# Attention, layer norm and routed expert block with final layer norm

A Trainium2 kernel in raw Bass, and a series of changes to it. Each change is traced through the code, then its result is given.

The kernel runs attention over eight batches, a layer norm and a router that scatters token rows by expert, then an expert loop over 128 slots, then a tail that sums, normalises and stores the output. Each engine has its own program, and `attention_loop`, `slot_loop` and `pair_loop` keep the engines in step through counted semaphores. In the expert loop PE does the matmuls, ACT the Silu and most bank copies, DVE the products and the copy into `eaT`, and the pool queue sends the results out. In the tail a pair p of token tiles alternates over `par`: SP loads the expert rows, DVE reduces tile 2p, PE sums tile 2p + 1 into `S_BANK[par]`, and ACT applies the normalisation into `f_out[par]`. `f_stat` counts seven per pair, `f_root` two and `f_fin` five, while `f_done` and `out_stored` guard the reuse of buffers.

## The inputs

The reference program's inputs, by name, type and shape:

~~~text
L0_attn_x: float32 [8, 256, 256]
L0_attn_Wq: float32 [256, 256]
L0_attn_Wk: float32 [64, 256]
L0_attn_Wv: float32 [64, 256]
L0_attn_Wo: float32 [256, 256]
L0_ffn_gate_w: float32 [32, 256]
L0_ffn_w11: float32 [32, 128, 256]
L0_ffn_w33: float32 [32, 128, 256]
L0_ffn_w22: float32 [32, 256, 128]
L0_ffn_sw1: float32 [256, 256]
L0_ffn_sw2: float32 [256, 256]
L0_ffn_sw3: float32 [256, 256]
~~~

## The kernel

This version passes the check below. Parts that the changes do not touch are left out, as marked.

~~~python
from contextlib import ExitStack
import concourse.bass as bass
from concourse import mybir
F32 = mybir.dt.float32
F32R = mybir.dt.float32r
BF16 = mybir.dt.bfloat16
I32 = mybir.dt.int32
U32 = mybir.dt.uint32
ALU = mybir.AluOpType
ACT = mybir.ActivationFunctionType
AX = mybir.AxisListType
P = 128
BATCH, SEQ, DIM = 8, 256, 256
TOKENS = BATCH * SEQ
TILES = TOKENS // P
KC = DIM // P
HEADS, GROUPS, HD = 16, 4, 16
REP = HEADS // GROUPS
PAIRS = HEADS // 2
QSCALE = 0.25
EXPERTS, INTER = 32, 128
RGROUPS, TOPG, TOPK = 8, 4, 6
ROUTE_SCALE = 2.5
EPS = 1e-5
ROW = DIM + 2
REGION = TOKENS + P
SLOTS = TOKENS * TOPK // P + EXPERTS
NO_ROW = 1 << 20
LN_STEPS = 10
GATE_STEPS = 24
F_STATS = 7
W_LOADED = 16 * 10
SET_UP = 9
BIG = 3.0e38
UNROLL = 8
C_ID, C_TRI, C_IOTA, C_REG, C_SLOT, C_END = 0, 128, 256, 288, 320, 321
def need(eng, semaphore, value):
    if not isinstance(value, int) or value > 0:
        eng.wait_ge(semaphore, value)
def need_apart(eng, semaphore, value, passed):
    need(eng, semaphore, value)
    if not isinstance(value, int):
        eng.sem_inc(passed, 1)
class Turn:
    def __init__(self, eng, turn, slot=None):
        keep = (lambda v: v) if isinstance(turn, int) else eng.snap
        self.turn, self.slot = turn, slot
        self.first = isinstance(turn, int) and turn == 0
        self.counts = {-1: turn, 0: keep(turn + 1), 1: keep(turn + 2)}
        self.counts16 = {d: keep(16 * self.counts[d]) for d in (-1, 0, 1)}
    def exists(self, k, ahead):
        at = self.slot if self.slot is not None else (k if self.first else UNROLL + k)
        return 0 <= at + ahead < SLOTS
    def wait(self, eng, semaphores, k, ahead, by=1, again=0):
        at = k + ahead
        d = at // UNROLL + again
        if d < -1:
            raise ValueError("not held in a register")
        need(eng, semaphores[at % UNROLL], (self.counts16 if by == 16 else self.counts)[d])
def build(nc, xT, x, wq, wk, wv, wo, bias, consts, gate_w, w13, w2, sw1, sw3, sw2, out):
    ctx, early = ExitStack(), ExitStack()
    with ctx:
        def sb(name, shape, dt=F32, where=ctx):
            return where.enter_context(nc.sbuf_tensor(name, shape, dt))
        def sem(name):
            return ctx.enter_context(nc.semaphore(name))
        def sems(name):
            return [sem(f"{name}{k}") for k in range(UNROLL)]
        def dram(name, shape, dt=F32):
            return nc.dram_tensor(name, shape, dt, kind="Internal").ap()
# ... lines 71 to 110 left out
        top_inv = sb("top_inv", [P, 2])
        weight = sb("weight", [P, 2, TOPK])
        onehot = sb("onehot", [P, 2, TOPK, EXPERTS])
        picked = sb("picked", [P, 2, TOPK, EXPERTS])
        chosen = sb("chosen", [P, 2, EXPERTS], BF16)
        seen = [[sb(f"seen{i}{j}", [P, EXPERTS], BF16) for j in range(2)] for i in range(2)]
        rank = sb("rank", [P, 2, TOPK])
        position = sb("position", [P, 2, TOPK], I32)
        cnt_i = sb("cnt_i", [P, EXPERTS], I32)
        cnt_s = sb("cnt_s", [P, EXPERTS], I32)
# ... lines 121 to 128 left out
        bias_sb = sb("bias_sb", [P, HEADS, SEQ], F32, early)
        wq_sb = sb("wq_sb", [P, KC, DIM], F32, early)
        wk_sb = sb("wk_sb", [P, KC, GROUPS * HD], F32, early)
        wv_sb = sb("wv_sb", [P, KC, P], F32, early)
        xt = [sb(f"xt{i}", [P, KC, SEQ], F32, early) for i in range(2)]
        xn = [sb(f"xn{i}", [P, 2, DIM], F32, early) for i in range(2)]
        q_hi = sb("q_hi", [P, 2, SEQ], F32R, early)
# ... lines 136 to 138 left out
        q_pack = [sb(f"q_pack{i}", [P, PAIRS, SEQ], F32R, early) for i in range(2)]
        k_pack = [sb(f"k_pack{i}", [P, GROUPS, 2, SEQ], F32R, early) for i in range(2)]
        v_sb = [sb(f"v_sb{i}", [P, 2, P], F32, early) for i in range(2)]
        s_neg = [sb(f"s_neg{i}", [P, 2, SEQ], F32, early) for i in range(4)]
        m_neg = sb("m_neg", [P, 4, 2], F32, early)
        probs = [[sb(f"probs{i}{q}", [P, REP, (q + 1) * P], F32, early) for q in range(2)] for i in range(2)]
        pT0 = [sb(f"pT0_{i}", [P, REP, SEQ], F32, early) for i in range(2)]
        pT1 = [sb(f"pT1_{i}", [P, REP, P], F32, early) for i in range(2)]
        l_inv = sb("l_inv", [P, SEQ], F32, early)
        early.close()
        late = ctx
        out_t = out.rearrange("b s d -> (b s) d").rearrange("(t p) d -> t p d", p=P)
        expert_w = sb("expert_w", [P, TILES * TOPK * DIM], F32, late)
        w13_sb = expert_w[:, 0:EXPERTS * KC * 2 * INTER].rearrange("p (e c n) -> p e c n", e=EXPERTS, c=KC)
        w2_sb = expert_w[:, EXPERTS * KC * 2 * INTER:].rearrange("p (e n) -> p e n", e=EXPERTS)
        sh_g = [sb(f"sh_g{m}", [P, 512], F32, late) for m in range(2)]
        sh_a = [sb(f"sh_a{m}", [P, 512], F32, late) for m in range(2)]
        xg = [sb(f"xg{i}", [P, ROW], F32, late) for i in range(UNROLL)]
        xgT = [sb(f"xgT{i}", [P, KC, P], F32, late) for i in range(4)]
        eg = [sb(f"eg{i}", [P, INTER], F32, late) for i in range(4)]
        ea = [sb(f"ea{i}", [P, INTER], F32, late) for i in range(2)]
        eaT = [sb(f"eaT{i}", [P, INTER], F32, late) for i in range(2)]
        rows_y = expert_w[:].rearrange("p (t n) -> p t n", t=TILES)
        f_out = [resid, x1[0]]
        f_resid = x1[1][:]
        y_sum = x1T[0][:, 0, :]
        f_bn = sb("f_bn", [P, 2, 2, 6])
        f_mv = sb("f_mv", [P, 2, 2, 2])
        f_small = sb("f_small", [P, 2, 8, 2])
        ey = [rows[:, k // 4, k % 4, 0:DIM] for k in range(UNROLL)]
        bank = [ctx.enter_context(nc.psum_tensor(f"bank{i}", [P, 512], F32)) for i in range(8)]
        S_BANK, T_BANK, O_BANK, L_BANK, KV_BANK, Q_BANK = bank[0:2], bank[2:4], bank[4], bank[5], bank[6], bank[7]
        w_loaded = sem("w_loaded")
        late_loaded = sem("late_loaded")
        xt_loaded = [sem(f"xt_loaded{i}") for i in range(2)]
        xn_loaded = [sem(f"xn_loaded{i}") for i in range(2)]
        set_up = sem("set_up")
        pool_set_up = sem("pool_set_up")
# ... lines 177 to 197 left out
        ea_turned, ea_copied, e_down = sems("ea_turned"), sems("ea_copied"), sems("e_down")
        ey_ready, ey_sent = sems("ey_ready"), sems("ey_sent")
        y_loaded = [sem(f"y_loaded{i}") for i in range(4)]
        f_summed, f_stat, f_root, f_fin, f_half, f_done = (
            sem("f_summed"), sem("f_stat"), sem("f_root"), sem("f_fin"), sem("f_half"), sem("f_done"))
        out_stored = [sem(f"out_stored{i}") for i in range(2)]
        block = ctx.enter_context(nc.Block())
        def attention_loop(eng, body):
            body(0, 0, 0, post=False, nxt=True)
            with eng.Fori(0, (BATCH - 2) // 2) as i:
                body(2 * i + 1, 1, i, post=True, nxt=True)
                body(2 * i + 2, 0, i + 1, post=True, nxt=True)
            body(BATCH - 1, 1, (BATCH - 1) // 2, post=True, nxt=False)
        def slot_loop(eng, step):
            for k in range(UNROLL):
                step(k, Turn(eng, 0))
            with eng.Fori(1, SLOTS // UNROLL - 1) as i:
                turn = Turn(eng, i)
                for k in range(UNROLL):
                    step(k, turn)
            for s in range(SLOTS - UNROLL, SLOTS + 2):
                step(s % UNROLL, Turn(eng, s // UNROLL, s))
        def pair_loop(eng, body):
            body(0, 0, 0)
            with eng.Fori(0, (TILES // 2 - 2) // 2) as i:
                body(2 * i + 1, 1, i)
                body(2 * i + 2, 0, i + 1)
            body(TILES // 2 - 1, 1, TILES // 4 - 1)
        @block.sync
        def _(sp):
# ... lines 228 to 230 left out
            def load_xt(b, par):
                need(sp, kv_projected, b - 1)
                sp.dma_start(xt[par][:], xT[:, bass.ds(b * SEQ, SEQ)].rearrange("(c p) t -> p c t", p=P)
                             ).then_inc(xt_loaded[par], 16)
            def load_xn(b, par):
                need(sp, ln_step, LN_STEPS * (b - 2) + 1)
                sp.dma_start(xn[par][:], x[bass.ds(b * SEQ, SEQ), :].rearrange("(t p) d -> p t d", p=P)
                             ).then_inc(xn_loaded[par], 16)
            def pack(b, par, h):
# ... lines 240 to 253 left out
                need(sp, scores_ready, 16 * (b - 1))
                src = q_scratch.rearrange("(i a) c d t -> a (c d) i t", a=2)
                for a in range(2):
                    for c1 in range(2):
                        r = 64 * a + 32 * c1
                        sp.dma_start(q_pack[par][r:r + 32].bitcast(F32), src[a]).then_inc(qk_packed[par], 16)
                ksrc = k_scratch.rearrange("g c d t -> (c d) g t")
                sp.wait_ge(set_up, SET_UP)
# ... lines 262 to 276 left out
            def keep_x1t(b, par):
                sp.wait_ge(x1t_copied, b + 1)
                sp.dma_start(x1T_all[:, :, bass.ds(b * SEQ, SEQ)], x1T[par][:]).then_inc(x1t_kept, 16)
            def body(b, par, h, post, nxt):
                if nxt:
                    if post:
                        load_xt(b + 1, 1 - par)
                    pack(b + 1, 1 - par, h + par)
                if post:
                    keep_x1t(b - 1, 1 - par)
                    if nxt:
                        load_xn(b + 1, 1 - par)
            attention_loop(sp, body)
            sp.wait_ge(ln_step, LN_STEPS * (BATCH - 1) + 1)
            sp.wait_ge(pv_done, 4 * BATCH)
            for c in range(4):
                e = slice(8 * c, 8 * c + 8)
                sp.dma_start(w13_sb[:, e], w13[:, e]).then_inc(late_loaded, 16)
            sp.dma_start(w2_sb, w2).then_inc(late_loaded, 16)
            keep_x1t(BATCH - 1, 1)
            sp.wait_ge(fin_step, 2)
            sp.wait_ge(pool_set_up, 4)
            with sp.Fori(0, EXPERTS) as e:
                at = sp.value_load(tail_at[0:1, bass.ds(e, 1)], min_val=0, max_val=EXPERTS * REGION)
                sp.dma_start(routed[bass.ds(at, P), :], empty[:]).then_inc(tails_written, 16)
            sp.dma_start(routed[EXPERTS * REGION:EXPERTS * REGION + P, :], empty[:]).then_inc(tails_written, 16)
            sp.wait_ge(tails_written, 16 * (EXPERTS + 1))
            sp.wait_ge(scattered, 16 * 2 * TOPK * BATCH)
            sp.wait_ge(fin_step, 15)
            def load_slot(s, k, turn):
                at = sp.value_load(slot_tab[0:1, 0, bass.ds(s, 1)], min_val=0, max_val=EXPERTS * REGION)
                if turn is not None:
                    sp.wait_ge(ey_sent[k], turn)
                sp.dma_start(xg[k][:], routed[bass.ds(at, P), :]).then_inc(xg_loaded[k], 16)
            sp.wait_ge(sh_added, 16)
            for k in range(UNROLL):
                load_slot(k, k, None)
            with sp.Fori(1, SLOTS // UNROLL) as i:
                sent = sp.snap(16 * i)
                for k in range(UNROLL):
                    load_slot(UNROLL * i + k, k, sent)
            for k in range(UNROLL):
                sp.wait_ge(ey_sent[k], 16 * SLOTS // UNROLL)
            y_view = expert_out.rearrange("(t p j) d -> t p (j d)", p=P, j=TOPK)
            def load_y(p, par, h):
                for t in range(2):
                    need(sp, y_loaded[2 * par + t], 16 * h)
                    sp.dma_start(rows_y[:, bass.ds(2 * p + t, 1), :].rearrange("p a n -> p (a n)"),
                                 y_view[bass.ds(2 * p + t, 1)].rearrange("a p n -> (a p) n")
                                 ).then_inc(y_loaded[2 * par + t], 16)
            def store(p, par):
                sp.wait_ge(f_half, p + 1)
                sp.wait_ge(f_done, p + 1)
                sp.dma_start(out_t[bass.ds(2 * p, 2)].rearrange("t p d -> p t d"), f_out[par][:]
                             ).then_inc(out_stored[par], 16)
            for p in range(4):
                load_y(p, p % 2, p // 2)
            with sp.Fori(0, TILES // 4 - 2) as i:
                store(2 * i, 0)
                load_y(2 * i + 4, 0, i + 2)
                store(2 * i + 1, 1)
                load_y(2 * i + 5, 1, i + 2)
            for p in range(TILES // 2 - 4, TILES // 2):
                store(p, p % 2)
            for k in range(2):
                sp.wait_ge(out_stored[k], 16 * TILES // 4)
        @block.tensor
        def _(pe):
            pe.wait_ge(w_loaded, W_LOADED)
            def project_q(b, par, h):
                pe.wait_ge(xt_loaded[par], 16 * (h + 1))
                need(pe, q_lo_ready, b)
                need(pe, x1t_copied, b - 2)
                for m in range(2):
                    for c in range(KC):
                        last = pe.matmul(Q_BANK[:, SEQ * m:SEQ * m + SEQ], wq_sb[:, c, P * m:P * m + P],
                                         xt[par][:, c, :], start=(c == 0), stop=(c == KC - 1))
                last.then_inc(q_projected, 1)
            def project_kv(b, par):
                need(pe, picks, 2 * (b - 2))
                for c in range(KC):
                    pe.matmul(KV_BANK[0:GROUPS * HD, 0:SEQ], wk_sb[:, c, :], xt[par][:, c, :],
                              start=(c == 0), stop=(c == KC - 1))
                for t in range(2):
                    for c in range(KC):
                        last = pe.matmul(KV_BANK[:, SEQ + P * t:SEQ + P * t + P], xt[par][:, c, P * t:P * t + P],
                                         wv_sb[:, c, :], start=(c == 0), stop=(c == KC - 1))
                last.then_inc(kv_projected, 1)
            def scores(b, par, h, g, u):
                pair, qb = u // 2, u % 2
                unit = 16 * b + 4 * g + u
                if g == 0 and u == 0:
                    pe.wait_ge(qk_packed[par], 96 * (h + 1))
                need(pe, biased, 2 * (unit - 2) + 2)
                n = (qb + 1) * P
                pe.matmul(S_BANK[qb][:, 0:2 * n], q_pack[par][:, 2 * g + pair, P * qb:P * qb + P],
                          k_pack[par][:, g, :, 0:n], start=True, stop=True).then_inc(scores_ready, 1)
            def turn_probs(b, g, j):
                n = 12 * b + 3 * g + j
# ... lines 376 to 388 left out
            def values(b, par, g):
                pe.wait_ge(pt_copied, 12 * b + 3 * g + 3)
                if g == 0:
                    pe.wait_ge(v_copied, b + 1)
                need(pe, normed, 4 * b + g)
                for bank_, lhs in ((O_BANK, v_sb[par]), (L_BANK, None)):
                    for kb, pT in ((0, pT0[g % 2]), (1, pT1[g % 2])):
                        for r in range(REP):
                            w = ones32[:] if lhs is None else lhs[:, kb, 32 * g:32 * g + 32]
                            last = pe.matmul(bank_[32 * r:32 * r + 32, P * kb:SEQ], w, pT[:, r, :],
                                             start=(kb == 0), stop=(kb == 1), skip_group_check=True)
                last.then_inc(pv_done, 1)
            def project_out(b, par):
                pe.wait_ge(normed, 4 * b + 4)
                pe.wait_ge(k_lo_ready, min(b + 3, BATCH) if isinstance(b, int) else b + 3)
                pe.wait_ge(v_copied, min(b + 3, BATCH) if isinstance(b, int) else b + 3)
                for t in range(2):
                    for g in range(GROUPS):
                        last = pe.matmul(KV_BANK[:, DIM * t:DIM * t + DIM], attn_T[par][:, g, P * t:P * t + P],
                                         wo_sb[:, g, :], start=(g == 0), stop=(g == GROUPS - 1))
                last.then_inc(wo_done, 1)
            def turn_x1(b, par):
                pe.wait_ge(x1_ready, 2 * b + 2)
                pe.wait_ge(q_lo_ready, min(b + 3, BATCH) if isinstance(b, int) else b + 3)
                for c in range(KC):
                    for t in range(2):
                        last = pe.transpose(Q_BANK[:, SEQ * c + P * t:SEQ * c + P * t + P],
                                            x1[par][:, t, P * c:P * c + P], ident)
                last.then_inc(x1t_ready, 1)
            def gate(b, par):
                pe.wait_ge(x1t_copied, b + 1)
                pe.wait_ge(ln_step, LN_STEPS * b + 1)
                for t in range(2):
                    for c in range(KC):
                        last = pe.matmul(KV_BANK[:, P * t:P * t + P], x1T[par][:, c, P * t:P * t + P],
                                         gw_sb[:, c, :], start=(c == 0), stop=(c == KC - 1))
                last.then_inc(logits_ready, 1)
            def ranks(b, par):
                pe.wait_ge(gate_step, GATE_STEPS * b + 22)
                for t in range(2):
                    at = KV_BANK[:, SEQ + EXPERTS * t:SEQ + EXPERTS * t + EXPERTS]
                    pe.matmul(at, tri[:], chosen[:, t, :], start=True, stop=False)
                    last = pe.matmul(at, ones_b[:], seen[par][t][:], start=False, stop=True)
                last.then_inc(ranks_ready, 1)
# ... lines 433 to 469 left out
            pe.wait_ge(picks, 2 * BATCH)
            pe.matmul(KV_BANK[:, 0:EXPERTS], ones_b[:], seen[0][0][:], start=True, stop=True).then_inc(counts_ready, 1)
            def shared(tb):
                n = 512
# ... lines 474 to 488 left out
            shared(0)
            with pe.Fori(1, TOKENS // 512) as tb:
                shared(tb)
            pe.wait_ge(fin_step, 14)
# ... lines 493 to 495 left out
            pe.wait_ge(fin_step, 15)
            pe.wait_ge(late_loaded, 16 * 5)
            pe.wait_ge(sh_added, TILES)
            def turn_rows(k, turn, ahead):
                at = (k + ahead) % UNROLL
                turn.wait(pe, xg_loaded, k, ahead, 16)
                for c in range(KC):
                    last = pe.transpose((KV_BANK, Q_BANK)[at % 2][:, P * c:P * c + P],
                                        xg[at][:, P * c:P * c + P], ident)
                last.then_inc(xg_turned[at], 1)
            def gate_up(k, turn, e):
                turn.wait(pe, xg_copied, k, 0)
                for c in range(KC):
                    last = pe.matmul(S_BANK[k % 2][:, 0:2 * INTER], xgT[k % 4][:, c, :],
                                     w13_sb[:, bass.ds(e, 1), c, :].rearrange("p a n -> p (a n)"),
                                     start=(c == 0), stop=(c == KC - 1))
                last.then_inc(gu_ready[k], 1)
            def turn_act(k, turn):
                at = (k - 1) % UNROLL
                turn.wait(pe, e_act, k, -1)
                pe.transpose(T_BANK[at % 2][:, 0:P], ea[at % 2][:], ident).then_inc(ea_turned[at], 1)
            def down(k, turn, e):
                at = (k - 2) % UNROLL
                turn.wait(pe, ea_copied, k, -2)
                if not turn.exists(k, 0):
                    turn.wait(pe, ey_ready, k, -4)
                pe.matmul((O_BANK, L_BANK)[at % 2][:, 0:DIM], eaT[at % 2][:],
                          w2_sb[:, bass.ds(e, 1), :].rearrange("p a n -> p (a n)"),
                          start=True, stop=True).then_inc(e_down[at], 1)
            def expert_of(slot):
                return pe.value_load(slot_tab[0:1, 1, bass.ds(slot, 1)], min_val=0, max_val=EXPERTS - 1)
            experts = {}
            def step(k, turn):
                slot = UNROLL * turn.turn + k
                if k == 0 and turn.exists(k, 0):
                    experts.clear()
                if turn.exists(k, 0):
                    experts[k] = expert_of(slot)
                    gate_up(k, turn, experts[k])
                if turn.exists(k, 2):
                    turn_rows(k, turn, 2)
                if turn.exists(k, -2):
                    if k < 2:
                        e = expert_of(slot - 2)
                    else:
                        e = experts[k - 2]
                    down(k, turn, e)
                if turn.exists(k, -1):
                    turn_act(k, turn)
            for k in range(2):
                turn_rows(k, Turn(pe, 0), 0)
            slot_loop(pe, step)
            def final(p, par, h):
                pe.wait_ge(y_loaded[2 * par + 1], 16 * (h + 1))
                need(pe, f_done, p - 1)
                tile = x_sum[:, bass.ds(2 * p + 1, 1), :].rearrange("p a d -> p (a d)")
                for j in range(TOPK + 1):
                    src = tile if j == TOPK else rows_y[:, bass.ds(2 * p + 1, 1), DIM * j:DIM * j + DIM
                                                        ].rearrange("p a d -> p (a d)")
                    last = pe.matmul(S_BANK[par][:, 0:DIM], ident, src, start=(j == 0), stop=(j == TOPK))
                last.then_inc(f_summed, 1)
            pair_loop(pe, final)
        @block.scalar
        def _(act):
            act.preload_act_table_set("natural_log_exp_and_others")
            def split_q(b):
                act.wait_ge(q_projected, b + 1)
                need(act, qk_stored, 128 * b)
                act.activation(q_hi[:].rearrange("p m t -> p (m t)"), Q_BANK[:], ACT.Copy, scale=QSCALE
                               ).then_inc(q_hi_ready, 1)
            def split_kv(b, par):
                act.wait_ge(kv_projected, b + 1)
                act.activation(k_hi[:], KV_BANK[0:GROUPS * HD, 0:SEQ], ACT.Copy).then_inc(k_hi_ready, 1)
                need(act, pv_done, 4 * (b - 1))
                act.activation(v_sb[par][:].rearrange("p t n -> p (t n)"), KV_BANK[:, SEQ:2 * SEQ], ACT.Copy
                               ).then_inc(v_copied, 1)
            def exps(b, g, u):
                pair, qb = u // 2, u % 2
                unit = 16 * b + 4 * g + u
                n = (qb + 1) * P
                if u == 0:
                    need(act, pt_ready, 3 * (4 * b + g - 1))
                for r in range(2):
                    act.wait_ge(biased, 2 * unit + r + 1)
                    act.activation(probs[g % 2][qb][:, 2 * pair + r, :], s_neg[u][:, r, 0:n], ACT.Exp,
                                   bias=m_neg[:, u, r:r + 1], scale=-1.0).then_inc(probs_ready, 1)
            def copy_pt(b, g, j):
                act.wait_ge(pt_ready, 12 * b + 3 * g + j + 1)
                if j == 0:
                    need(act, pv_done, 4 * b + g - 1)
                if j < 2:
                    dst = pT0[g % 2][:, 2 * j:2 * j + 2, :]
                else:
                    dst = pT1[g % 2][:]
                act.activation(dst.rearrange("p r t -> p (r t)"), T_BANK[(3 * g + j) % 2][:], ACT.Copy
                               ).then_inc(pt_copied, 1)
            def ln_first_root(b):
                act.wait_ge(ln_step, LN_STEPS * b + 6)
                act.activation(small[:, 1, :], small[:, 0, :], ACT.Ln).then_inc(ln_root, 1)
                act.wait_ge(ln_root, 2 * b + 1)
                act.activation(small[:, 2, :], small[:, 1, :], ACT.Exp, scale=-0.5).then_inc(ln_root, 1)
            def copy_x1t(b, par):
                act.wait_ge(x1t_ready, b + 1)
                need(act, x1t_kept, 16 * b)
                act.activation(x1T[par][:].rearrange("p c t -> p (c t)"), Q_BANK[:], ACT.Copy
                               ).then_inc(x1t_copied, 1)
            def gate_exps(b):
                act.wait_ge(logits_ready, b + 1)
                act.activation(e_neg[:], KV_BANK[:, 0:SEQ].rearrange("p (t e) -> p t e", e=P)[:, :, 0:EXPERTS],
                               ACT.Exp, scale=-1.0).then_inc(gate_exp, 1)
            def body(b, par, h, post, nxt):
                o = 1 - par
# ... lines 608 to 632 left out
            def shared(tb):
                for m in range(2):
                    act.wait_ge(sh_up, 2 * tb + m + 1)
                    need(act, sh_act, 2 * tb + m - 1)
                    act.activation(sh_g[m][:], S_BANK[m][:], ACT.Silu).then_inc(sh_silu, 1)
            shared(0)
            with act.Fori(1, TOKENS // 512) as tb:
                shared(tb)
            def copy_rows(k, turn, ahead):
                at = (k + ahead) % UNROLL
                turn.wait(act, xg_turned, k, ahead)
                act.activation(xgT[at % 4][:].rearrange("p c t -> p (c t)"),
                               (KV_BANK, Q_BANK)[at % 2][:, 0:DIM], ACT.Copy).then_inc(xg_copied[at], 1)
            def step(k, turn):
                if k >= UNROLL - 2 and turn.exists(k, 0):
                    turn.wait(act, ey_sent, k, 0, 16, again=-1)
                if turn.exists(k, 0):
                    turn.wait(act, gu_ready, k, 0)
                    act.activation(eg[k % 4][:], S_BANK[k % 2][:, 0:INTER], ACT.Silu).then_inc(e_silu[k], 1)
                if turn.exists(k, -2):
                    at = (k - 2) % UNROLL
                    turn.wait(act, e_down, k, -2)
                    if k >= 2:
                        turn.wait(act, ey_sent, k, -2, 16, again=-1)
                    act.activation(ey[at], (O_BANK, L_BANK)[at % 2][:, 0:DIM], ACT.Copy,
                                   scale=xg[at][:, DIM + 1:DIM + 2]).then_inc(ey_ready[at], 1)
                if turn.exists(k, 2):
                    copy_rows(k, turn, 2)
            for k in range(2):
                copy_rows(k, Turn(act, 0), 0)
            slot_loop(act, step)
            def final_apply(p, par, h):
                act.wait_ge(f_fin, 5 * p + 5)
                need(act, out_stored[par], 16 * h)
                for t, src in enumerate((f_resid[:, par, :], S_BANK[par][:, 0:DIM])):
                    last = act.activation(f_out[par][:, t, :], src, ACT.Identity, scale=f_small[:, par, 6, t:t + 1],
                                          bias=f_small[:, par, 7, t:t + 1])
                    if t == 0:
                        last.then_inc(f_half, 1)
                last.then_inc(f_done, 1)
            def final(p, par, h):
                act.wait_ge(f_stat, F_STATS * p + F_STATS)
                act.activation(f_small[:, par, 1, :], f_small[:, par, 0, :], ACT.Ln).then_inc(f_root, 1)
                act.wait_ge(f_root, 2 * p + 1)
                act.activation(f_small[:, par, 2, :], f_small[:, par, 1, :], ACT.Exp, scale=-0.5).then_inc(f_root, 1)
                if not isinstance(p, int) or p > 0:
                    final_apply(p - 1, 1 - par, h - 1 + par)
            act.preload_act_table_set("natural_log_exp_and_others")
            pair_loop(act, final)
            final_apply(TILES // 2 - 1, 1, TILES // 4 - 1)
        @block.vector
        def _(dve):
            dve.memset(ones32[:], 1.0).then_inc(set_up, 1)
            dve.memset(ones_b[:], 1.0).then_inc(set_up, 1)
            dve.memset(seen[0][0][:], 0.0).then_inc(set_up, 1)
            dve.memset(one_row[:], 1.0).then_inc(set_up, 1)
            for i in range(2):
                dve.memset(k_pack[i][P // 2:P, :, 0, :].bitcast(F32), 0.0).then_inc(set_up, 1)
                dve.memset(k_pack[i][0:P // 2, :, 1, :].bitcast(F32), 0.0).then_inc(set_up, 1)
            dve.wait_ge(w_loaded, W_LOADED)
            dve.tensor_copy(tri[:], cst[:, C_TRI:C_TRI + P]).then_inc(set_up, 1)
            def split_q(b):
                dve.wait_ge(q_hi_ready, b + 1)
                need(dve, qk_stored, 128 * b)
                dve.scalar_tensor_tensor(q_lo[:].rearrange("p m t -> p (m t)"), Q_BANK[:], QSCALE,
                                         q_hi[:].rearrange("p m t -> p (m t)").bitcast(F32),
                                         ALU.mult, ALU.subtract).then_inc(q_lo_ready, 1)
            def split_k(b):
                dve.wait_ge(v_copied, b + 1)
                need(dve, qk_stored, 128 * b)
                dve.tensor_tensor(k_lo[:], KV_BANK[0:GROUPS * HD, 0:SEQ], k_hi[:].bitcast(F32), ALU.subtract
                                  ).then_inc(k_lo_ready, 1)
            def bias_max(b, g, u):
                pair, qb = u // 2, u % 2
                unit = 16 * b + 4 * g + u
                n = (qb + 1) * P
                dve.wait_ge(scores_ready, unit + 1)
                need_apart(dve, probs_ready, 2 * (unit - 4) + 2, dve_passed)
                for r in range(2):
                    dve.tensor_tensor_reduce(
                        out=s_neg[u][:, r, 0:n], in0=S_BANK[qb][:, n * r:n * r + n],
                        in1=bias_sb[:, REP * g + 2 * pair + r, SEQ - n:SEQ], scale=-1.0, scalar=BIG,
                        op0=ALU.add, op1=ALU.min, accum_out=m_neg[:, u, r:r + 1]).then_inc(biased, 1)
            def norm(b, par, g):
                dve.wait_ge(pv_done, 4 * b + g + 1)
                need(dve, normed, 4 * b + g)
                if g == 0:
                    need(dve, wo_done, b - 1)
                dve.reciprocal(l_inv[:], L_BANK[:, 0:SEQ]).then_inc(l_inv_ready, 1)
                dve.wait_ge(l_inv_ready, 4 * b + g + 1)
                dve.tensor_tensor(attn_T[par][:, g, :], O_BANK[:, 0:SEQ], l_inv[:], ALU.mult).then_inc(normed, 1)
            def ln_stats(b, par, h):
# ... lines 725 to 728 left out
                dve.tensor_tensor(resid[:].rearrange("p t d -> p (t d)"), KV_BANK[:],
                                  xn[par][:].rearrange("p t d -> p (t d)"), ALU.add).then_inc(ln_step, 1)
                dve.wait_ge(ln_step, n + 1)
                for t in range(2):
                    dve.bn_stats(bn[:, t, :], resid[:, t, :]).then_inc(ln_step, 1)
                need_apart(dve, ln_step, n + 3, dve_passed)
                for t in range(2):
                    dve.bn_aggr(mv[:, t, :], bn[:, t, :]).then_inc(ln_step, 1)
                dve.wait_ge(ln_step, n + 5)
                dve.tensor_scalar(small[:, 0, :], mv[:, :, 1], EPS, None, ALU.add).then_inc(ln_step, 1)
            def polish(semaphore, n, cols, w):
                v, y, a, c, d, r = (cols[:, k, 0:w] for k in (0, 2, 3, 4, 5, 6))
                dve.tensor_tensor(a, y, y, ALU.mult).then_inc(semaphore, 1)
                dve.wait_ge(semaphore, n + 1)
                dve.tensor_tensor(c, a, v, ALU.mult).then_inc(semaphore, 1)
                dve.wait_ge(semaphore, n + 2)
                dve.tensor_scalar(d, c, -0.5, 1.5, ALU.mult, ALU.add).then_inc(semaphore, 1)
                dve.wait_ge(semaphore, n + 3)
                dve.tensor_tensor(r, y, d, ALU.mult).then_inc(semaphore, 1)
                dve.wait_ge(semaphore, n + 4)
            def ln_apply(b, par):
                dve.wait_ge(ln_root, 2 * b + 2)
                polish(ln_step, LN_STEPS * b + 6, small, 2)
                need(dve, x1t_ready, b)
                need(dve, rows_copied, 4 * b)
                for t in range(2):
                    dve.tensor_scalar(x1[par][:, t, :], resid[:, t, :], mv[:, t, 0:1], small[:, 6, t:t + 1],
                                      ALU.subtract, ALU.mult).then_inc(x1_ready, 1)
# ... lines 757 to 759 left out
                def op(k, ins):
                    ins.then_inc(gate_step, 1)
                    done[0] = k
                def after(k):
                    need_apart(dve, gate_step, n + k, dve_passed)
# ... lines 765 to 892 left out
            def shared(tb):
                for m in range(2):
                    dve.wait_ge(sh_silu, 2 * tb + m + 1)
                    need(dve, sh_down, 4 * tb)
                    dve.tensor_tensor(sh_a[m][:], T_BANK[m][:], sh_g[m][:], ALU.mult).then_inc(sh_act, 1)
                for t in range(4):
                    tile = x_sum[:, bass.ds(4 * tb + t, 1), :].rearrange("p a d -> p (a d)")
                    dve.wait_ge(sh_down, 4 * tb + t + 1)
                    dve.tensor_tensor(tile, (O_BANK, L_BANK)[t % 2][:, 0:DIM], tile, ALU.add).then_inc(sh_added, 1)
            dve.wait_ge(rows_copied, 4 * BATCH)
            shared(0)
            with dve.Fori(1, TOKENS // 512) as tb:
                shared(tb)
            dve.wait_ge(slots_turned, 1)
            dve.tensor_copy(slot_tab[0:1].rearrange("a k s -> a (k s)"), KV_BANK[0:1, 0:2 * P]).then_inc(fin_step, 1)
            def step(k, turn):
                if turn.exists(k, 0):
                    turn.wait(dve, e_silu, k, 0)
                    dve.tensor_tensor(ea[k % 2][:], S_BANK[k % 2][:, INTER:2 * INTER], eg[k % 4][:], ALU.mult
                                      ).then_inc(e_act[k], 1)
                if turn.exists(k, -1):
                    at = (k - 1) % UNROLL
                    turn.wait(dve, ea_turned, k, -1)
                    dve.tensor_copy(eaT[at % 2][:], T_BANK[at % 2][:, 0:P]).then_inc(ea_copied[at], 1)
            slot_loop(dve, step)
            def final_stage2(p, par):
                dve.wait_ge(f_root, 2 * p + 2)
                polish(f_fin, 5 * p, f_small[:, par], 2)
                dve.scalar_tensor_tensor(f_small[:, par, 7, :], f_mv[:, par, :, 0], -1.0, f_small[:, par, 6, :],
                                         ALU.mult, ALU.mult).then_inc(f_fin, 1)
            def final(p, par, h):
                n = F_STATS * p
                tile = x_sum[:, bass.ds(2 * p, 1), :].rearrange("p a d -> p (a d)")
                dve.wait_ge(y_loaded[2 * par], 16 * (h + 1))
                need(dve, f_stat, n)
                dve.tensor_reduce(y_sum, rows_y[:, bass.ds(2 * p, 1), :].rearrange("p a (j d) -> p (a d) j", j=TOPK), AX.X, ALU.add
                                  ).then_inc(f_stat, 1)
                dve.wait_ge(f_stat, n + 1)
                need(dve, f_done, p - 1)
                dve.tensor_tensor(f_resid[:, par, :], y_sum, tile, ALU.add).then_inc(f_stat, 1)
                dve.wait_ge(f_summed, p + 1)
                dve.bn_stats(f_bn[:, par, 1, :], S_BANK[par][:, 0:DIM]).then_inc(f_stat, 1)
                dve.wait_ge(f_stat, n + 2)
                dve.bn_stats(f_bn[:, par, 0, :], f_resid[:, par, :]).then_inc(f_stat, 1)
                need_apart(dve, f_stat, n + 4, dve_passed)
                for t in range(2):
                    dve.bn_aggr(f_mv[:, par, t, :], f_bn[:, par, t, :]).then_inc(f_stat, 1)
                dve.wait_ge(f_stat, n + 6)
                dve.tensor_scalar(f_small[:, par, 0, :], f_mv[:, par, :, 1], EPS, None, ALU.add).then_inc(f_stat, 1)
                if not isinstance(p, int) or p > 0:
                    final_stage2(p - 1, 1 - par)
            pair_loop(dve, final)
            final_stage2(TILES // 2 - 1, 1)
        @block.gpsimd
        def _(pool):
            pool.memset(empty[:, 0:DIM], 0.0).then_inc(pool_set_up, 1)
            pool.memset(empty[:, DIM:DIM + 1].bitcast(I32), NO_ROW).then_inc(pool_set_up, 1)
            pool.memset(empty[:, DIM + 1:ROW], 0.0).then_inc(pool_set_up, 1)
            pool.iota(codes[:], [[P * TOPK, TILES], [1, TOPK]], base=0, channel_multiplier=TOPK
                      ).then_inc(pool_set_up, 1)
            def dispatch(b, par):
                need_apart(pool, x1_ready, 2 * b + 2, pool_passed)
                need_apart(pool, scattered, 16 * 2 * TOPK * b, pool_passed)
                pool.tensor_copy(x_sum[:, bass.ds(2 * b, 2), :], x1[par][:]).then_inc(rows_copied, 1)
                for t in range(2):
                    ins = pool.tensor_copy(rows[:, t, :, 0:DIM],
                                           x1[par][:, t, :].unsqueeze(1).to_broadcast([P, TOPK, DIM]))
                    if t == 1:
                        ins.then_inc(rows_copied, 1)
                    else:
                        ins.then_inc(first_copied, 1)
                pool.tensor_copy(rows[:, :, :, DIM:DIM + 1].bitcast(I32),
                                 codes[:, bass.ds(2 * b, 2), :].unsqueeze(3)).then_inc(rows_copied, 1)
                need_apart(pool, gate_step, GATE_STEPS * b + 18, pool_passed)
                pool.tensor_copy(rows[:, :, :, DIM + 1:ROW], weight[:].unsqueeze(3)).then_inc(rows_copied, 1)
# ... lines 968 to 970 left out
                for t in range(2):
                    for j in range(TOPK):
                        pool.indirect_dma_start(
                            routed, bass.IndirectOffsetOnAxis(ap=position[:, t, j:j + 1], axis=0),
                            rows[:, t, j, :], None).then_inc(scattered, 16)
            pool.wait_ge(pool_set_up, 4)
            dispatch(0, 0)
            with pool.Fori(0, (BATCH - 2) // 2) as i:
                dispatch(2 * i + 1, 1)
                dispatch(2 * i + 2, 0)
            dispatch(BATCH - 1, 1)
            def send(k, count):
                need_apart(pool, ey_ready[k], count, pool_passed)
                pool.indirect_dma_start(
                    expert_out, bass.IndirectOffsetOnAxis(ap=xg[k][:, DIM:DIM + 1].bitcast(I32), axis=0),
                    ey[k], None, bounds_check=TOKENS * TOPK - 1, oob_is_err=False
                ).then_inc(ey_sent[k], 16)
# ... lines 988 to 991 left out
_OUT = (BATCH, SEQ, DIM)
# ... lines 993 to 1005 left out
def kernel(L0_attn_x, L0_attn_Wq, L0_attn_Wk, L0_attn_Wv, L0_attn_Wo, L0_ffn_gate_w,
# ... lines 1007 to 1010 left out
    def chunks(w, pad=0):
        t = np.asarray(w).T
        t = np.concatenate([t, np.zeros((t.shape[0], pad), t.dtype)], 1) if pad else t
        return np.ascontiguousarray(t.reshape(-1, P, t.shape[1]).transpose(1, 0, 2))
# ... lines 1015 to 1031 left out
    args = {n: nc.dram_tensor(n, a.shape, mybir.dt.from_np(a.dtype), kind="ExternalInput").ap()
            for n, a in arrays.items()}
    out = nc.dram_tensor("out", _OUT, F32, kind="ExternalOutput").ap()
# ... lines 1035 to 1038 left out
~~~

## The check

Each version is built for the chip and then run in the instruction-level simulator with its race detector on. The run must end, and the outputs must be finite and agree with the reference within bounds. A version can fail by a data race (a PSUM bank conflict among them), a semaphore race, a deadlock, NaN or inf, wrong values, a read of memory that it has not written, or a refusal by the build. The simulator fills memory that was never written with NaN and refuses most reads of bytes that still belong to an earlier tile.

## Change 1, to the kernel above

~~~diff
--- before.py
+++ after.py
@@ -324,20 +324,11 @@
                     sp.dma_start(rows_y[:, bass.ds(2 * p + t, 1), :].rearrange("p a n -> p (a n)"),
                                  y_view[bass.ds(2 * p + t, 1)].rearrange("a p n -> (a p) n")
                                  ).then_inc(y_loaded[2 * par + t], 16)
-            def store(p, par):
-                sp.wait_ge(f_half, p + 1)
-                sp.wait_ge(f_done, p + 1)
-                sp.dma_start(out_t[bass.ds(2 * p, 2)].rearrange("t p d -> p t d"), f_out[par][:]
-                             ).then_inc(out_stored[par], 16)
-            for p in range(4):
-                load_y(p, p % 2, p // 2)
-            with sp.Fori(0, TILES // 4 - 2) as i:
-                store(2 * i, 0)
-                load_y(2 * i + 4, 0, i + 2)
-                store(2 * i + 1, 1)
-                load_y(2 * i + 5, 1, i + 2)
-            for p in range(TILES // 2 - 4, TILES // 2):
-                store(p, p % 2)
+            for p in range(2):
+                load_y(p, p, 0)
+            with sp.Fori(1, TILES // 4) as h:
+                load_y(2 * h, 0, h)
+                load_y(2 * h + 1, 1, h)
             for k in range(2):
                 sp.wait_ge(out_stored[k], 16 * TILES // 4)
         @block.tensor
@@ -670,13 +661,17 @@
                     if t == 0:
                         last.then_inc(f_half, 1)
                 last.then_inc(f_done, 1)
+                act.wait_ge(f_half, p + 1)
+                act.wait_ge(f_done, p + 1)
+                act.dma_start(out_t[bass.ds(2 * p, 2)].rearrange("t p d -> p t d"), f_out[par][:]
+                              ).then_inc(out_stored[par], 16)
             def final(p, par, h):
+                if not isinstance(p, int) or p > 0:
+                    final_apply(p - 1, 1 - par, h - 1 + par)
                 act.wait_ge(f_stat, F_STATS * p + F_STATS)
                 act.activation(f_small[:, par, 1, :], f_small[:, par, 0, :], ACT.Ln).then_inc(f_root, 1)
                 act.wait_ge(f_root, 2 * p + 1)
                 act.activation(f_small[:, par, 2, :], f_small[:, par, 1, :], ACT.Exp, scale=-0.5).then_inc(f_root, 1)
-                if not isinstance(p, int) or p > 0:
-                    final_apply(p - 1, 1 - par, h - 1 + par)
             act.preload_act_table_set("natural_log_exp_and_others")
             pair_loop(act, final)
             final_apply(TILES // 2 - 1, 1, TILES // 4 - 1)
@@ -930,17 +925,17 @@
                 dve.wait_ge(f_stat, n + 1)
                 need(dve, f_done, p - 1)
                 dve.tensor_tensor(f_resid[:, par, :], y_sum, tile, ALU.add).then_inc(f_stat, 1)
+                dve.wait_ge(f_stat, n + 2)
+                dve.bn_stats(f_bn[:, par, 0, :], f_resid[:, par, :]).then_inc(f_stat, 1)
+                if not isinstance(p, int) or p > 0:
+                    final_stage2(p - 1, 1 - par)
                 dve.wait_ge(f_summed, p + 1)
                 dve.bn_stats(f_bn[:, par, 1, :], S_BANK[par][:, 0:DIM]).then_inc(f_stat, 1)
-                dve.wait_ge(f_stat, n + 2)
-                dve.bn_stats(f_bn[:, par, 0, :], f_resid[:, par, :]).then_inc(f_stat, 1)
                 need_apart(dve, f_stat, n + 4, dve_passed)
                 for t in range(2):
                     dve.bn_aggr(f_mv[:, par, t, :], f_bn[:, par, t, :]).then_inc(f_stat, 1)
                 dve.wait_ge(f_stat, n + 6)
                 dve.tensor_scalar(f_small[:, par, 0, :], f_mv[:, par, :, 1], EPS, None, ALU.add).then_inc(f_stat, 1)
-                if not isinstance(p, int) or p > 0:
-                    final_stage2(p - 1, 1 - par)
             pair_loop(dve, final)
             final_stage2(TILES // 2 - 1, 1)
         @block.gpsimd
~~~

The change moves the output store from SP's `store` into ACT's `final_apply`, turns SP's tail into loads and waits, runs `final_apply` first in ACT's `final`, and calls `final_stage2` before the `f_summed` wait. Two things are to be checked: whether the reordered waits on `f_stat`, `f_root`, `f_fin` and `f_done` form no cycle, and whether `out_stored[par]` orders each store's read of `f_out[par]` before its next write.

DVE's `final(p)`, with n = 7p, still raises `f_stat` seven times. `final_stage2(p - 1, 1 - par)` now follows the third and waits for `f_root` 2p, which ACT raises in `final(p - 1)` once `f_stat` is 7p, so once DVE's `final(p - 1)` has ended. ACT's `final(p)` first runs `final_apply` for p - 1, which needs `f_fin` 5p from that stage, and only then awaits `f_stat` 7p + 7. The `f_done` p - 1 that DVE and PE await comes from `final_apply` for p - 2, at the head of ACT's `final(p - 1)`. Every wait points back, so no cycle closes.

`need(act, out_stored[par], 16 * h)`, with h = p // 2, precedes the two activations that write `f_out[par]`. Only ACT stores that buffer, 16 per store, so 16h means that all h earlier stores, p - 2 included, have finished. Each store follows `act.wait_ge(f_half, p + 1)` and `act.wait_ge(f_done, p + 1)`. SP loads pairs 0 to 7, and its wait for 64 is met by four stores per parity.

Verdict: it passes the check.

Result: the version passed the check.

## Change 2, to the kernel above

~~~diff
--- before.py
+++ after.py
@@ -148,9 +148,8 @@
         early.close()
         late = ctx
         out_t = out.rearrange("b s d -> (b s) d").rearrange("(t p) d -> t p d", p=P)
-        expert_w = sb("expert_w", [P, TILES * TOPK * DIM], F32, late)
-        w13_sb = expert_w[:, 0:EXPERTS * KC * 2 * INTER].rearrange("p (e c n) -> p e c n", e=EXPERTS, c=KC)
-        w2_sb = expert_w[:, EXPERTS * KC * 2 * INTER:].rearrange("p (e n) -> p e n", e=EXPERTS)
+        w13_sb = sb("w13_sb", [P, EXPERTS, KC, 2 * INTER], F32, late)
+        w2_sb = sb("w2_sb", [P, EXPERTS, DIM], F32, late)
         sh_g = [sb(f"sh_g{m}", [P, 512], F32, late) for m in range(2)]
         sh_a = [sb(f"sh_a{m}", [P, 512], F32, late) for m in range(2)]
         xg = [sb(f"xg{i}", [P, ROW], F32, late) for i in range(UNROLL)]
@@ -158,10 +157,10 @@
         eg = [sb(f"eg{i}", [P, INTER], F32, late) for i in range(4)]
         ea = [sb(f"ea{i}", [P, INTER], F32, late) for i in range(2)]
         eaT = [sb(f"eaT{i}", [P, INTER], F32, late) for i in range(2)]
-        rows_y = expert_w[:].rearrange("p (t n) -> p t n", t=TILES)
-        f_out = [resid, x1[0]]
-        f_resid = x1[1][:]
-        y_sum = x1T[0][:, 0, :]
+        rows_y = [w13_sb[:, 3 * i:3 * i + 3].rearrange("p e c n -> p (e c n)") for i in range(4)]
+        f_out = w2_sb[:, 0:4].rearrange("p (k t) d -> p k t d", k=2)
+        f_resid = w2_sb[:, 4:6]
+        y_sum = w2_sb[:, 6, :]
         f_bn = sb("f_bn", [P, 2, 2, 6])
         f_mv = sb("f_mv", [P, 2, 2, 2])
         f_small = sb("f_small", [P, 2, 8, 2])
@@ -292,7 +291,7 @@
             for c in range(4):
                 e = slice(8 * c, 8 * c + 8)
                 sp.dma_start(w13_sb[:, e], w13[:, e]).then_inc(late_loaded, 16)
-            sp.dma_start(w2_sb, w2).then_inc(late_loaded, 16)
+            sp.dma_start(w2_sb[:], w2).then_inc(late_loaded, 16)
             keep_x1t(BATCH - 1, 1)
             sp.wait_ge(fin_step, 2)
             sp.wait_ge(pool_set_up, 4)
@@ -318,24 +317,29 @@
             for k in range(UNROLL):
                 sp.wait_ge(ey_sent[k], 16 * SLOTS // UNROLL)
             y_view = expert_out.rearrange("(t p j) d -> t p (j d)", p=P, j=TOPK)
-            def load_y(p, par, h):
+            def load_y(p, par, again=True):
                 for t in range(2):
-                    need(sp, y_loaded[2 * par + t], 16 * h)
-                    sp.dma_start(rows_y[:, bass.ds(2 * p + t, 1), :].rearrange("p a n -> p (a n)"),
-                                 y_view[bass.ds(2 * p + t, 1)].rearrange("a p n -> (a p) n")
+                    if again:
+                        if t == 0:
+                            sp.wait_ge(f_stat, F_STATS * (p - 2) + 1)
+                        else:
+                            sp.wait_ge(f_summed, p - 1)
+                    sp.dma_start(rows_y[2 * par + t], y_view[bass.ds(2 * p + t, 1)].rearrange("a p n -> (a p) n")
                                  ).then_inc(y_loaded[2 * par + t], 16)
             def store(p, par):
                 sp.wait_ge(f_half, p + 1)
                 sp.wait_ge(f_done, p + 1)
-                sp.dma_start(out_t[bass.ds(2 * p, 2)].rearrange("t p d -> p t d"), f_out[par][:]
+                sp.dma_start(out_t[bass.ds(2 * p, 2)].rearrange("t p d -> p t d"), f_out[:, par]
                              ).then_inc(out_stored[par], 16)
-            for p in range(4):
-                load_y(p, p % 2, p // 2)
+            load_y(0, 0, False)
+            load_y(1, 1, False)
+            load_y(2, 0)
             with sp.Fori(0, TILES // 4 - 2) as i:
+                load_y(2 * i + 3, 1)
                 store(2 * i, 0)
-                load_y(2 * i + 4, 0, i + 2)
+                load_y(2 * i + 4, 0)
                 store(2 * i + 1, 1)
-                load_y(2 * i + 5, 1, i + 2)
+            load_y(TILES // 2 - 1, 1)
             for p in range(TILES // 2 - 4, TILES // 2):
                 store(p, p % 2)
             for k in range(2):
@@ -550,8 +554,7 @@
                 need(pe, f_done, p - 1)
                 tile = x_sum[:, bass.ds(2 * p + 1, 1), :].rearrange("p a d -> p (a d)")
                 for j in range(TOPK + 1):
-                    src = tile if j == TOPK else rows_y[:, bass.ds(2 * p + 1, 1), DIM * j:DIM * j + DIM
-                                                        ].rearrange("p a d -> p (a d)")
+                    src = rows_y[2 * par + 1][:, DIM * j:DIM * j + DIM] if j < TOPK else tile
                     last = pe.matmul(S_BANK[par][:, 0:DIM], ident, src, start=(j == 0), stop=(j == TOPK))
                 last.then_inc(f_summed, 1)
             pair_loop(pe, final)
@@ -665,7 +668,7 @@
                 act.wait_ge(f_fin, 5 * p + 5)
                 need(act, out_stored[par], 16 * h)
                 for t, src in enumerate((f_resid[:, par, :], S_BANK[par][:, 0:DIM])):
-                    last = act.activation(f_out[par][:, t, :], src, ACT.Identity, scale=f_small[:, par, 6, t:t + 1],
+                    last = act.activation(f_out[:, par, t, :], src, ACT.Identity, scale=f_small[:, par, 6, t:t + 1],
                                           bias=f_small[:, par, 7, t:t + 1])
                     if t == 0:
                         last.then_inc(f_half, 1)
@@ -925,7 +928,7 @@
                 tile = x_sum[:, bass.ds(2 * p, 1), :].rearrange("p a d -> p (a d)")
                 dve.wait_ge(y_loaded[2 * par], 16 * (h + 1))
                 need(dve, f_stat, n)
-                dve.tensor_reduce(y_sum, rows_y[:, bass.ds(2 * p, 1), :].rearrange("p a (j d) -> p (a d) j", j=TOPK), AX.X, ALU.add
+                dve.tensor_reduce(y_sum, rows_y[2 * par].rearrange("p (j d) -> p d j", j=TOPK), AX.X, ALU.add
                                   ).then_inc(f_stat, 1)
                 dve.wait_ge(f_stat, n + 1)
                 need(dve, f_done, p - 1)
~~~

The change splits `expert_w` into `w13_sb` and `w2_sb`, makes `rows_y` four reused slots in `w13_sb`, places `f_out`, `f_resid` and `y_sum` in `w2_sb`, and reorders SP's loads and stores. Two things are to be checked: whether `load_y`'s waits on `f_stat` and `f_summed` cover the last read of each reused slot, and whether all expert matmuls finish reading both weight buffers before the tail overwrites them.

A slot holds 3 * 2 * 256 = 1536 values, which is six rows of 256. `rows_y[2 * par]` is read by DVE's `tensor_reduce`, `rows_y[2 * par + 1]` by PE's `final`. Before refilling them for pair p, `load_y` awaits `f_stat` at 7(p - 2) + 1 and `f_summed` at p - 1. `need(dve, f_stat, n)` precedes the reduce, so that count is the reduce's own; `f_summed` comes from the last matmul of pair p - 2, and matmuls complete in program order. SP's new order closes no circle: `store(p, par)` needs pair p + 1, and loads through p + 3 are already issued, while `load_y` for p needs stores only up to p - 6.

`gate_up` reads `w13_sb` and `down` reads `w2_sb`. SP issues `load_y(0, 0, False)` after `ey_sent[k]` reaches 16 * 128 // 8 = 256 for all eight k. Each `send` follows `ey_ready[k]`, whose copy follows `e_down`, which depends on that slot's `gate_up`. `y_sum`, `f_resid` and `f_out` are first written behind `y_loaded[0]`, so both weight buffers are free.

Verdict: it passes the check.

Result: the version passed the check.

## Change 3, to the kernel above

~~~diff
--- before.py
+++ after.py
@@ -930,10 +930,12 @@
                 dve.wait_ge(f_stat, n + 1)
                 need(dve, f_done, p - 1)
                 dve.tensor_tensor(f_resid[:, par, :], y_sum, tile, ALU.add).then_inc(f_stat, 1)
+                dve.wait_ge(f_stat, n + 2)
+                dve.bn_stats(f_bn[:, par, 0, :], f_resid[:, par, :]).then_inc(f_stat, 1)
+                if not isinstance(p, int) or p > 0:
+                    final_stage2(p - 1, 1 - par)
                 dve.wait_ge(f_summed, p + 1)
                 dve.bn_stats(f_bn[:, par, 1, :], S_BANK[par][:, 0:DIM]).then_inc(f_stat, 1)
-                dve.wait_ge(f_stat, n + 2)
-                dve.bn_stats(f_bn[:, par, 0, :], f_resid[:, par, :]).then_inc(f_stat, 1)
                 need_apart(dve, f_stat, n + 4, dve_passed)
                 for t in range(2):
                     dve.bn_aggr(f_mv[:, par, t, :], f_bn[:, par, t, :]).then_inc(f_stat, 1)
~~~

The change moves the `bn_stats` of `f_resid` ahead of the `f_summed` wait and inserts a `final_stage2(p - 1, 1 - par)` call after it, leaving the end of `final` as printed. Two things are to be checked: whether `f_stat` reaches `n + 4` only after both `bn_stats`, and whether `f_fin` advances by exactly five per pair, as the waits in `polish` and `final_apply` assume.

In `final`, the reduce takes `f_stat` to n + 1, the add to n + 2, the moved `bn_stats` to n + 3 and the `bn_stats` of `S_BANK[par]` to n + 4. The wait for n + 4 therefore has both statistics behind it.

`final` now calls `final_stage2(p - 1, 1 - par)` twice, once before the `f_summed` wait and once after the closing `tensor_scalar`. Each call raises `f_fin` five times. For p = 1 the first call brings it to 5. The second enters `polish` with n = 0 again and writes `a`; `dve.wait_ge(semaphore, n + 1)` asks for 1, already passed, so `dve.tensor_tensor(c, a, v, ALU.mult)` reads `a` unordered.

The Trainium skill, on the page "VectorE: DVE Perf Modes", says the drain does not make such a same-engine read safe. Here old and new bytes agree, so a chip is unharmed; at p = 2 pair 1's stage awaits 6 to 9 with `f_fin` at 10, and its fresh columns are unordered. The second call also rewrites columns 6 and 7, which ACT's `final_apply` reads, but after this multiply.

Verdict: it fails with a data race.

Result: the version failed with a data race.

~~~text
RaceCondition: Single-core race (core 0)
READ(f_small) without proper synchronization with prior op WRITE(f_small) which is DVE instruction #1220, but this READ is only synchronized with DVE instructions through #1218.
Prior Instruction I-5728 : DVE TensorTensor wait:S[f_root]>=R[DVE_tmp_5691] out=[dt.float32@f_small_set+6:[[32, 128], [1, 2]]] in=[dt.float32@f_small_set+4:[[32, 128], [1, 2]], dt.float32@f_small_set+4:[[32, 128], [1, 2]]] op=AluOpType.mult  update:S[f_fin]++1
Current Instruction I-5730 : DVE TensorTensor wait:S[f_fin]>=R[DVE_tmp_5697] out=[dt.float32@f_small_set+8:[[32, 128], [1, 2]]] in=[dt.float32@f_small_set+6:[[32, 128], [1, 2]], dt.float32@f_small_set:[[32, 128], [1, 2]]] op=AluOpType.mult  update:S[f_fin]++1
~~~

## Change 4, to the kernel above

~~~diff
--- before.py
+++ after.py
@@ -670,13 +670,17 @@
                     if t == 0:
                         last.then_inc(f_half, 1)
                 last.then_inc(f_done, 1)
+                act.wait_ge(f_half, p + 1)
+                act.wait_ge(f_done, p + 1)
+                act.dma_start(out_t[bass.ds(2 * p, 2)].rearrange("t p d -> p t d"), f_out[par][:]
+                              ).then_inc(out_stored[par], 16)
             def final(p, par, h):
+                if not isinstance(p, int) or p > 0:
+                    final_apply(p - 1, 1 - par, h - 1 + par)
                 act.wait_ge(f_stat, F_STATS * p + F_STATS)
                 act.activation(f_small[:, par, 1, :], f_small[:, par, 0, :], ACT.Ln).then_inc(f_root, 1)
                 act.wait_ge(f_root, 2 * p + 1)
                 act.activation(f_small[:, par, 2, :], f_small[:, par, 1, :], ACT.Exp, scale=-0.5).then_inc(f_root, 1)
-                if not isinstance(p, int) or p > 0:
-                    final_apply(p - 1, 1 - par, h - 1 + par)
             act.preload_act_table_set("natural_log_exp_and_others")
             pair_loop(act, final)
             final_apply(TILES // 2 - 1, 1, TILES // 4 - 1)
@@ -930,17 +934,17 @@
                 dve.wait_ge(f_stat, n + 1)
                 need(dve, f_done, p - 1)
                 dve.tensor_tensor(f_resid[:, par, :], y_sum, tile, ALU.add).then_inc(f_stat, 1)
+                dve.wait_ge(f_stat, n + 2)
+                dve.bn_stats(f_bn[:, par, 0, :], f_resid[:, par, :]).then_inc(f_stat, 1)
+                if not isinstance(p, int) or p > 0:
+                    final_stage2(p - 1, 1 - par)
                 dve.wait_ge(f_summed, p + 1)
                 dve.bn_stats(f_bn[:, par, 1, :], S_BANK[par][:, 0:DIM]).then_inc(f_stat, 1)
-                dve.wait_ge(f_stat, n + 2)
-                dve.bn_stats(f_bn[:, par, 0, :], f_resid[:, par, :]).then_inc(f_stat, 1)
                 need_apart(dve, f_stat, n + 4, dve_passed)
                 for t in range(2):
                     dve.bn_aggr(f_mv[:, par, t, :], f_bn[:, par, t, :]).then_inc(f_stat, 1)
                 dve.wait_ge(f_stat, n + 6)
                 dve.tensor_scalar(f_small[:, par, 0, :], f_mv[:, par, :, 1], EPS, None, ALU.add).then_inc(f_stat, 1)
-                if not isinstance(p, int) or p > 0:
-                    final_stage2(p - 1, 1 - par)
             pair_loop(dve, final)
             final_stage2(TILES // 2 - 1, 1)
         @block.gpsimd
~~~

The change adds an ACT-issued store of `f_out[par]` to `final_apply`, runs `final_apply` first in ACT's `final`, and calls `final_stage2` before the `f_summed` wait; SP's code is untouched. Two things are to be checked: whether the reordered waits on `f_root`, `f_fin` and `f_done` form no cycle, and whether each `out_stored[par]` threshold implies that every earlier DMA reading `f_out[par]` has finished.

ACT's `final(p)` opens with `final_apply` for p - 1, which awaits `f_fin` 5p. DVE raises that in `final_stage2(p - 1, 1 - par)`, before its `f_summed` wait and after `f_root` 2p, which ACT raised in `final(p - 1)`. `f_done` p - 1 comes from `final_apply` for p - 2, one ACT pass earlier. No circle closes.

SP's `store(p, par)` still runs, and `final_apply` now ends in its own `act.dma_start(out_t[bass.ds(2 * p, 2)]` copy. Both await `f_half` and `f_done` at p + 1, and both write `f_out[par]` to the same rows of `out`. For pair 0 neither awaits the other's 16 on `out_stored[0]`. The Trainium skill, on the page "DMA: Bandwidth & Descriptors", leaves only a completion semaphore to order two DMAs, so these two writes are unordered.

Their bytes agree, so that overlap alone would not harm a chip. The second fault, which bites only from pair 2, could: each pair adds 32, so `need(act, out_stored[par], 16 * h)` with h = 1 passes while a copy may still be reading `f_out[0]`.

Verdict: it fails with a data race.

Result: the version failed with a data race.

~~~text
RaceCondition: Single-core race (core 0)
WRITE(out) without proper synchronization with prior op WRITE(out) that updates out_stored0 to 16, but this WRITE only waited on out_stored0 >= 0. Both are SDMA packets (numbered per (queue, engine) ring, over the whole run, in the order their producers registered them): prior is packets on HWDGE queue of Activation (qActDynamicHW) engines 0,1,2,3,4,5,6,7,8,9,10,11,12,13,14,15 (#0 on engine 0); current is packets on HWDGE queue of SP (qSPDynamicHW) engines 0,1,2,3,4,5,6,7,8,9,10,11,12,13,14,15 (#320 on engine 0): different DMA queues, and nothing but a waited semaphore orders packets across qu [cut]
[cut]
~~~

## Change 5, on top of change 1

~~~diff
--- before.py
+++ after.py
@@ -936,6 +936,8 @@
                     dve.bn_aggr(f_mv[:, par, t, :], f_bn[:, par, t, :]).then_inc(f_stat, 1)
                 dve.wait_ge(f_stat, n + 6)
                 dve.tensor_scalar(f_small[:, par, 0, :], f_mv[:, par, :, 1], EPS, None, ALU.add).then_inc(f_stat, 1)
+                if not isinstance(p, int) or p > 0:
+                    final_stage2(p - 1, 1 - par)
             pair_loop(dve, final)
             final_stage2(TILES // 2 - 1, 1)
         @block.gpsimd
~~~

The change adds a guarded `final_stage2(p - 1, 1 - par)` call after the `tensor_scalar` at the end of DVE's `final`. Two things are to be checked: whether the `f_fin` increments per pair match the five that `polish` and `final_apply` count on, and whether every write to `f_small[:, 1 - par]` is ordered against ACT's reads of it as scale and bias in `final_apply`.

`final_stage2` raises `f_fin` five times, four in `polish` and one in the `scalar_tensor_tensor`. DVE's `final(1)` now runs it twice for pair 0, before the `f_summed` wait and after the closing `tensor_scalar`. `f_fin` therefore stands at 10 when `final(1)` ends, where the version it starts from had 5.

`final_apply` for pair 1 waits for 5 * 1 + 5 = 10, then reads `f_small[:, par, 6, t:t + 1]` and `f_small[:, par, 7, t:t + 1]` with `par` = 1. ACT calls it first in `final(2)`, straight after pair 1's `Exp`. Those columns are first written by `final_stage2` for pair 1, which DVE reaches in `final(2)` after a reduce over 1536 values, an add, a `bn_stats` and the `f_root` 4 which that same `Exp` raises. The 10 comes from the end of `final(1)`, so ACT reads columns that nothing has written.

The repeated `polish` is a second fault: its wait for 1 passes at 5, and `c` reads `a` unordered. That read still finds bytes from the first call; ACT's read finds none.

Verdict: it reads memory that it has not written, or goes out of bounds.

Result: the version read memory that it had not written, or went out of bounds.

~~~text
RuntimeError: Attempt to read data for sbuf tensor f_small (id: 123) accessed memory that's uninitialized
~~~

## Change 6, on top of change 2

~~~diff
--- before.py
+++ after.py
@@ -521,8 +521,6 @@
             def down(k, turn, e):
                 at = (k - 2) % UNROLL
                 turn.wait(pe, ea_copied, k, -2)
-                if not turn.exists(k, 0):
-                    turn.wait(pe, ey_ready, k, -4)
                 pe.matmul((O_BANK, L_BANK)[at % 2][:, 0:DIM], eaT[at % 2][:],
                           w2_sb[:, bass.ds(e, 1), :].rearrange("p a n -> p (a n)"),
                           start=True, stop=True).then_inc(e_down[at], 1)
~~~

The change removes from PE's `down` the `ey_ready` wait that ran only in steps where `turn.exists(k, 0)` is false. Two things are to be checked: whether in the last two steps another wait orders ACT's read of `O_BANK` or `L_BANK` for slot s-4 before `down` for slot s-2 overwrites it, and whether in all earlier steps `gate_up`'s `xg_copied` wait supplies that order.

`SLOTS` is 128, so steps 128 and 129 run `down` for slots 126 and 127 without `gate_up`. Slot 126 waits on `ea_copied`, which DVE raises in step 127 after first awaiting `e_silu` of slot 127. ACT issues that Silu after step 126's copy of slot 124 out of `O_BANK`, and its queue is strict FIFO, so slot 124 is ordered.

Slot 127's `ea_copied` comes from DVE's step 128, which awaits no `e_silu`. Its chain runs back through `ea_turned` and `e_act` to the Silu of slot 127, the first activation in ACT's step 127. ACT copies slot 125 out of `L_BANK` after that Silu, behind a further wait on `ey_sent`. Nothing PE awaits covers that copy.

In steps up to 127, `gate_up` for slot s awaits `xg_copied`, raised at the end of ACT's step s - 2, after its copy of slot s - 4; those hold. In step 129 PE writes `L_BANK` against ACT's unordered read, and the Trainium skill's page "PSUM — Partial Sum Buffer" says the hardware does not arbitrate two engines on one bank and quadrant.

Verdict: it fails with a data race.

Result: the version failed with a data race.

~~~text
PsumBankConflict: PSUM bank conflict (core 0): PE WRITE(bank5) and the earlier Activation READ(bank5) both use PSUM bank 5, partitions 0-31, and nothing orders them: the earlier instruction is Activation instruction #798 and engine PE is only synchronized with Activation instructions through #797. Two engines may not access one 2048-byte PSUM bank within the same 32-partition quadrant at the same time, reads included and whether or not their bytes overlap (here partitions 0-127 on Activation and 0-127 on PE): the bank is one single-ported RAM per partition and the hardware does not arbitrate. On trn2 the NEFF runs to completion and NRT reports TRAINIUM_NC_ERROR_TYPE_PSUM_COLLISION (NRT_EXEC_COMPLETED_WITH_ERR, code 1004), a colliding read can return corrupted data and a colliding Activation or DVE write is mostly dropped; measured for every pairing of a PE write, an Activation read or write and a DVE read or write in one block, clean across quadrants and across banks. Order the two with a semaphore wait, or put them on different banks. (neuron-cc's scheduler fences such pairs, in a pass concourse does not run; Tile serializes the accesses to each PSUM bank.)
[cut]
~~~

## Change 7, on top of change 1

~~~diff
--- before.py
+++ after.py
@@ -661,17 +661,13 @@
                     if t == 0:
                         last.then_inc(f_half, 1)
                 last.then_inc(f_done, 1)
-                act.wait_ge(f_half, p + 1)
-                act.wait_ge(f_done, p + 1)
-                act.dma_start(out_t[bass.ds(2 * p, 2)].rearrange("t p d -> p t d"), f_out[par][:]
-                              ).then_inc(out_stored[par], 16)
             def final(p, par, h):
-                if not isinstance(p, int) or p > 0:
-                    final_apply(p - 1, 1 - par, h - 1 + par)
                 act.wait_ge(f_stat, F_STATS * p + F_STATS)
                 act.activation(f_small[:, par, 1, :], f_small[:, par, 0, :], ACT.Ln).then_inc(f_root, 1)
                 act.wait_ge(f_root, 2 * p + 1)
                 act.activation(f_small[:, par, 2, :], f_small[:, par, 1, :], ACT.Exp, scale=-0.5).then_inc(f_root, 1)
+                if not isinstance(p, int) or p > 0:
+                    final_apply(p - 1, 1 - par, h - 1 + par)
             act.preload_act_table_set("natural_log_exp_and_others")
             pair_loop(act, final)
             final_apply(TILES // 2 - 1, 1, TILES // 4 - 1)
@@ -936,6 +932,8 @@
                     dve.bn_aggr(f_mv[:, par, t, :], f_bn[:, par, t, :]).then_inc(f_stat, 1)
                 dve.wait_ge(f_stat, n + 6)
                 dve.tensor_scalar(f_small[:, par, 0, :], f_mv[:, par, :, 1], EPS, None, ALU.add).then_inc(f_stat, 1)
+                if not isinstance(p, int) or p > 0:
+                    final_stage2(p - 1, 1 - par)
             pair_loop(dve, final)
             final_stage2(TILES // 2 - 1, 1)
         @block.gpsimd
~~~

The change removes the ACT-issued store from `final_apply`, moves the `final_apply` call back to the end of ACT's `final`, and adds a `final_stage2` call at the end of DVE's `final`. Two things are to be checked: whether `f_fin` advances by five per pair, as `polish` and `final_apply` count, and whether some queue still writes `out` and raises `out_stored[par]` to the values awaited.

DVE's `final` now calls `final_stage2(p - 1, 1 - par)` before the `f_summed` wait and again after the closing `tensor_scalar`, and each call raises `f_fin` five times. For p = 1 the first call takes it from 0 to 5. The second runs `polish` with n = 0 again: `dve.tensor_tensor(a, y, y, ALU.mult)` writes `a` in `f_small[:, 0]`, the wait for n + 1 = 1 has long been met, and `dve.tensor_tensor(c, a, v, ALU.mult)` reads `a` with no order after that write. Pair 0's old and new bytes agree, so a chip survives this read; at p = 2 the stage for pair 1 awaits 6 to 9 with `f_fin` at 10, and its fresh columns are unordered.

In the version it starts from, `final_apply` held the only store, and SP's tail only loads and waits. With the store gone nothing writes `out` or raises `out_stored`. ACT first feels that when `final_apply` for pair 2 awaits 16 on `out_stored[0]`, inside `final(3)`. The unordered read stands two pairs earlier, in `final(1)`, so the race comes first.

Verdict: it fails with a data race.

Result: the version failed with a data race.

~~~text
RaceCondition: Single-core race (core 0)
READ(f_small) without proper synchronization with prior op WRITE(f_small) which is DVE instruction #1220, but this READ is only synchronized with DVE instructions through #1218.
Prior Instruction I-5682 : DVE TensorTensor wait:S[f_root]>=R[DVE_tmp_5645] out=[dt.float32@f_small_set+6:[[32, 128], [1, 2]]] in=[dt.float32@f_small_set+4:[[32, 128], [1, 2]], dt.float32@f_small_set+4:[[32, 128], [1, 2]]] op=AluOpType.mult  update:S[f_fin]++1
Current Instruction I-5684 : DVE TensorTensor wait:S[f_fin]>=R[DVE_tmp_5651] out=[dt.float32@f_small_set+8:[[32, 128], [1, 2]]] in=[dt.float32@f_small_set+6:[[32, 128], [1, 2]], dt.float32@f_small_set:[[32, 128], [1, 2]]] op=AluOpType.mult  update:S[f_fin]++1
~~~
